# A change to a kernel

A Trainium2 kernel in raw Bass. Each change is traced through the code before it is run; then its result is given, and at the end why.

## The inputs

The reference program's inputs, by name, type and shape:

~~~text
x: float32 [8, 256, 256]
ctx_1024: float32 [8, 77, 256]
L0_attn_W_qkv: float32 [256, 768]
L0_attn_W_proj: float32 [256, 256]
L0_attn_b_proj: float32 [256]
L0_xattn_wq: float32 [256, 256]
L0_xattn_bq: float32 [256]
L0_xattn_wk: float32 [256, 256]
L0_xattn_bk: float32 [256]
L0_xattn_wv: float32 [256, 256]
L0_xattn_bv: float32 [256]
L0_xattn_wo: float32 [256, 256]
L0_xattn_bo: float32 [256]
L0_ffn_Wg: float32 [8, 256]
L0_ffn_W1: float32 [8, 682, 256]
L0_ffn_W2: float32 [8, 682, 256]
L0_ffn_W3: float32 [8, 256, 682]
L1_attn_ln_gamma: float32 [256]
L1_attn_ln_beta: float32 [256]
L1_attn_Wq: float32 [256, 1024]
L1_attn_Wk: float32 [256, 1024]
L1_attn_Wv: float32 [256, 1024]
L1_attn_Wo: float32 [1024, 256]
L1_xattn_Wv: float32 [16, 16]
L1_xattn_Wk: float32 [16, 16]
L1_xattn_Wq: float32 [16, 16]
L1_xattn_Wo: float32 [256, 256]
L1_xattn_bo: float32 [256]
L1_ffn_Wr: float32 [8, 256]
L1_ffn_W1: float32 [8, 1024, 256]
L1_ffn_b1: float32 [8, 1024]
L1_ffn_W2: float32 [8, 256, 1024]
L1_ffn_b2: float32 [8, 256]
~~~

## The kernel

This version passes the check below. Parts that the changes do not touch are left out, as marked.

~~~python
from contextlib import ExitStack
import concourse.bass as bass
from concourse import mybir
P = 128
ALU = mybir.AluOpType
ACT = mybir.ActivationFunctionType
AX = mybir.AxisListType
F32 = mybir.dt.float32
BF16 = mybir.dt.bfloat16
I32 = mybir.dt.int32
U32 = mybir.dt.uint32
B, S, D = 8, 256, 256
SC = 77
HEADS = 16
QT_N = S // P
DT = D // P
TILES = B * QT_N
# ... lines 18 to 21 left out
HALF_WINDOW = 64
MASKED = -1.0e30
EXPERTS = 8
TOP = 2
# ... lines 26 to 31 stand in the diff
              wq=None, wk=None, wv=None, wo=None, bq=None, bk=None, bv=None, bo=None,
              ctx_dram=None, x_landed=(), w_landed=(), route=None,
              other_loads=None, pending=None):
    X, ident, identb, neg_half, eps = env["X"], env["ident"], env["identb"], env["neg_half"], env["eps"]
# ... lines 36 to 47 left out
    NG = HEADS // HG
    UG = HG // G
    GP = dv // dh
    NT = NG // GP
    NF_OUT = NT + 1
# ... lines 53 to 69 left out
    NF, NK = len(fev), len(kev)
# ... lines 71 to 85 left out
    with ExitStack() as stack:
        def sb(n, shape, dt=F32):
            return stack.enter_context(nc.sbuf_tensor(f"{name}_{n}", shape, dt))
        used = []
        def sem(n):
            used.append(nc.alloc_semaphore(f"{name}_{n}"))
            return used[-1]
# ... lines 93 to 95 left out
        RING = 1 if route else 2
# ... lines 97 to 120 left out
        stats_done, var_done, rstd_done, xn_done = sem("stats"), sem("var"), sem("rstd"), sem("xn")
        ctx_landed = [sem("ctx0"), sem("ctx1")] if cross else None
        front_done, front_free = sem("front_done"), sem("front_free")
        keys_done, keys_free = sem("keys_done"), sem("keys_free")
        scores_done, max_done = sem("scores"), sem("max")
        exp_done, rtot_done, norm_done = sem("exp"), sem("rtot"), sem("norm")
        turned, turned_free = sem("turned"), [sem("turned_free0"), sem("turned_free1")]
        out_done, out_free = sem("out_done"), sem("out_free")
        init_done = sem("init")
        INITS = (2 if dh == 16 else 0) + (NB if windowed else 0)
        NO = NG + 1
        bias_done, veps_done, carried = sem("bias"), sem("veps"), sem("carried")
# ... lines 133 to 139 stand in the diff
            counts = sb("counts", [P, 2, QT_N, EXPERTS])
            place, picked = sb("place", [P, QT_N, EXPERTS]), sb("picked", [P, TOP, QT_N, EXPERTS])
            slot_f, slot_i = sb("slot_f", [P, TOP, QT_N]), sb("slot_i", [P, 2, QT_N, TOP], I32)
            apart, odds, first_gate = sb("apart", [P, QT_N]), sb("odds", [P, QT_N]), sb("first_gate", [P, QT_N])
            r_carrier = sb("r_carrier", [P, 1])
            r_carried, r_copied = sem("r_carried"), sem("r_copied")
            r_cell = sb("r_cell", [P, 1])
            r_init = sem("r_init")
            r_link = sem("r_link")
            r_var_done, r_veps_done, r_rstd_done, r_xn_done = (sem(n) for n in ("r_var", "r_veps", "r_rstd", "r_xn"))
            r_filled, r_emptied = sem("r_filled"), sem("r_emptied")
            both_done, apart_done, odds_done = sem("both"), sem("apart"), sem("odds")
            slot_done, scattered = sem("slot"), [sem("scattered0"), sem("scattered1")]
            LINKS = 15
# ... lines 154 to 162 left out
        def run(step, front, tail, eng):
            front(-1, 0)
            for i in range(NU - LOOK, NU):
                step("first", -1, 1, i)
            def batch(kind, b, par):
                for i in range(NU):
                    if kind != "last":
                        front(b, 1 - par, i)
                    step(kind, b, par, i)
            batch("start", 0, 0)
            with eng.Fori(0, B // 2 - 1) as pair:
                for par in (1, 0):
                    batch("mid", pair * 2 + 2 - par, par)
            batch("last", B - 1, 1)
            tail(B - 1, 1)
        with nc.Block() as block:
# ... lines 179 to 194 left out
            def _(eng):
                if not cross:
                    if other_loads:
                        other_loads(eng)
                    return
                def load(b, par, i):
                    if i is not None and i != 0:
                        return
                    if i is not None:
                        eng.wait_ge(front_done, count(NF, b - 1, f_at[("ct", 0)]))
                    eng.dma_start(ctx_in[0:SC, par, :], ctx_dram[bass.ds(b + 1, 1)].rearrange("a s d -> (a s) d")
                                  ).then_inc(ctx_landed[par], 16)
# ... lines 207 to 213 stand in the diff
                    for s, n in ((r_link, LINKS), (r_var_done, 1), (r_xn_done, 1), (r_copied, 3), (both_done, 1), (apart_done, 1), (slot_done, 1)):
                        eng.sem_inc(s, n)
                for s, n in ((stats_done, QT_N), (var_done, 1), (xn_done, QT_N), (keys_free, NK),
                             (max_done, NU), (rtot_done, NU),
                             (turned_free[1], NU // 2)):
                    eng.sem_inc(s, n)
                eng.sem_inc(out_free, 1)
# ... lines 221 to 323 left out
                def route_step(b, par, i):
# ... lines 325 to 327 left out
                    def linked(ins):
                        ins.then_inc(r_link, 1)
                        eng.wait_ge(r_link, count(LINKS, b, links[0]))
                        links[0] += 1
                    def carry(j):
                        eng.wait_ge(r_copied, count(3, b, j - 1))
                        eng.tensor_copy(r_carrier[:, :], eps[:, 0:1]).then_inc(r_copied, 1)
                    if i == 1:
                        eng.wait_ge(out_free, count(NF_OUT, b, NT))
# ... lines 337 to 343 left out
                        ins.then_inc(r_var_done, 1)
                    elif i == 2:
# ... lines 346 to 352 stand in the diff
                        eng.wait_ge(r_emptied, count(3, b, 1))
                        carry(2)
                        for q in range(QT_N):
                            ins = eng.max(top[:, q, :], logits[:, q, :])
                        linked(ins)
                        eng.tensor_tensor(apart[:, :], top[:, :, 1], top[:, :, 0], ALU.subtract).then_inc(apart_done, 1)
# ... lines 359 to 364 stand in the diff
                                                    index_f[:, :, k].unsqueeze(2).to_broadcast([P, QT_N, EXPERTS]), ALU.is_equal)
                        linked(ins)
                        eng.tensor_tensor(both[:, :, :], chosen[:, 0, :, :], chosen[:, 1, :, :], ALU.add).then_inc(both_done, 1)
# ... lines 368 to 374 stand in the diff
                        linked(eng.tensor_tensor(gate[:, :, 1], first_gate[:, :], odds[:, :], ALU.mult))
                        assert links[0] == 8
                    elif i == 7:
                        taken = route["taken"]
                        eng.wait_ge(r_emptied, count(3, b, 2))
                        for q in range(QT_N):
                            linked(eng.tensor_tensor(place[:, q, :], counts[:, 0, q, :], taken[:, :], ALU.add))
                            linked(eng.tensor_tensor(taken[:, :], counts[:, 1, q, :], taken[:, :], ALU.add))
                        linked(eng.tensor_tensor(picked[:, :, :, :], chosen[:, :, :, :],
# ... lines 384 to 390 stand in the diff
                        eng.sem_inc(slot_done, 1)
                def totals(nb, j):
# ... lines 393 to 395 left out
                def add_projection(b):
# ... lines 397 to 400 left out
                    eng.tensor_tensor(xb, xb, ps_o[:, :].rearrange("p (q d) -> p q d", q=QT_N), ALU.add
                                      ).then_inc(out_free, 1)
                def tail(b, par):
                    add_projection(b)
                    for i in range(NU):
                        route_step(b, par, i)
                    if route:
                        route["list_blocks"](eng)
# ... lines 409 to 508 left out
                def tail(b, par):
                    group_out(b, NG - 1)
                    for i in range(NU):
                        route_step(b, i)
# ... lines 513 to 584 left out
                def tail(b, par):
                    if route:
                        for i in range(NU):
                            route_step(b, par, i)
                        for j in range(QT_N * TOP):
                            send(b, par, j)
                        eng.wait_ge(scattered[0], B // 2 * 64 + 16)
                        eng.wait_ge(scattered[1], (B // 2 + 1) * 64)
                run(step, front, tail, eng)
            @block.tensor
            def _(eng):
# ... lines 596 to 760 left out
                def tail(b, par):
                    values(b, par, NG - 1)
                    projection(b)
                    for i in range(NU):
                        route_step(b, par, i)
                def projection(b):
                    eng.wait_ge(out_free, count(NF_OUT, b, NT - 1))
                    for q in range(QT_N):
                        for g in range(NT):
                            ins = eng.matmul(ps_o[:, q * D:(q + 1) * D], o_t[:, g, q * P:(q + 1) * P], wo[:, g, :],
                                             start=(g == 0), stop=(g == NT - 1))
                    ins.then_inc(out_done, 1)
# ... lines 773 to 779 stand in the diff
    PAIRS = HEADS // 2
    RING = 6
# ... lines 782 to 788 left out
    at = {ev: g for g, ev in enumerate(events)}
    on_scalar = [e[0] in "xq" for _, e in events]
    with ExitStack() as stack:
        def sb(n, shape, dt=F32):
            return stack.enter_context(nc.sbuf_tensor(f"{name}_{n}", shape, dt))
        used = []
        def sem(n):
            used.append(nc.alloc_semaphore(f"{name}_{n}"))
            return used[-1]
# ... lines 798 to 812 left out
        made = sem("made")
        taken_scalar, taken_vector = sem("taken_scalar"), sem("taken_vector")
        scores_done, max_done, exp_done = sem("scores"), sem("max"), sem("exp")
        rtot_done, norm_done, turned = sem("rtot"), sem("norm"), sem("turned")
        even_out, odd_out = sem("even_out"), sem("odd_out")
        values_done, o_out = sem("values"), sem("o_out")
        projected, added = sem("projected"), sem("added")
        def taken(eng, g):
# ... lines 821 to 826 left out
        steps = [(b, p) for b in range(B) for p in range(PAIRS)]
        def ahead(b, p, n):
# ... lines 829 to 840 stand in the diff
                        eng.wait_ge(stats_done, (b + 1) * QT_N)
                        for q in range(QT_N):
                            ins = eng.bn_aggr(mv[:, q, :], stats[:, q, :])
                        ins.then_inc(var_done, 1)
                    else:
                        eng.wait_ge(rstd_done, b + 1)
                        if b:
                            eng.wait_ge(made, at[b - 1, "x"] + 1)
# ... lines 849 to 851 left out
                def take(nb, e):
# ... lines 853 to 855 left out
                    eng.wait_ge(made, g + 1)
# ... lines 857 to 864 left out
                def maxima(b, p):
                    for k in range(2):
# ... lines 867 to 869 left out
                        eng.tensor_reduce(nmax[:, j % RING, :], src, AX.X, ALU.max, negate=True).then_inc(max_done, 1)
# ... lines 871 to 874 left out
                def add_projection(b):
                    eng.wait_ge(projected, b + 1)
# ... lines 877 to 884 stand in the diff
                        norm(b, part)
# ... lines 886 to 889 left out
                norm(1, 2)
# ... lines 891 to 897 stand in the diff
                        maxima(*ahead(b, p, 2))
# ... lines 899 to 901 left out
                    if b < B - 1:
                        for e in PLAN.get(p, []):
# ... lines 904 to 912 stand in the diff
            @block.scalar
            def _(eng):
                def take(nb, e):
# ... lines 916 to 918 left out
                    eng.wait_ge(made, g + 1)
# ... lines 920 to 962 left out
            def _(eng):
                def spread(b):
                    eng.wait_ge(var_done, b + 1)
                    eng.tensor_tensor(veps[:, :], mv[:, :, 1], eps[:, 0:QT_N], ALU.add).then_inc(veps_done, 1)
                    eng.wait_ge(veps_done, b + 1)
                    eng.tensor_tensor(rstd[:, :], veps[:, :], neg_half[:, 0:QT_N], ALU.pow).then_inc(rstd_done, 1)
                def normalise(b, p):
                    j = b * HEADS + 2 * p
                    eng.wait_ge(rtot_done, nth(b, p))
                    v = prob[:, j % RING:j % RING + 2, :, :].rearrange("p h q s -> p (h q) s")
# ... lines 973 to 988 stand in the diff
            def _(eng):
                for s, v in w_landed:
# ... lines 991 to 1087 left out
MAX_BLOCKS = TILES * TOP + EXPERTS
ROWS = TABLE_BLOCKS * P
LISTED = MAX_BLOCKS + 2
def expert_weights(nc, stack, name, columns, tiles, wa, wd, b1=None, b2=None):
    def sb(n, shape):
        return stack.enter_context(nc.sbuf_tensor(f"{name}_{n}", shape, F32))
    w = dict(up=[sb(f"w_up{i}", [P, DT, columns]) for i in range(2)],
             down=[sb(f"w_down{i}", [P, tiles, D]) for i in range(2)],
             b_up=[sb(f"b_up{i}", [P, tiles]) for i in range(2)] if b1 is not None else None,
             b_down=[sb(f"b_down{i}", [P, D]) for i in range(2)] if b1 is not None else None,
             landed=[nc.alloc_semaphore(f"{name}_weights{i}") for i in range(2)], loads=4 if b1 is not None else 2)
    def load(eng, e, par):
        landed = w["landed"][par]
        def one(d):
            return d[bass.ds(e, 1)].rearrange("a r c -> (a r) c")
        eng.dma_start(w["up"][par][:, :, :], one(wa).rearrange("(c p) h -> p c h", p=P)).then_inc(landed, 16)
        eng.dma_start(w["down"][par][:, :, :], one(wd).rearrange("(k p) d -> p k d", p=P)).then_inc(landed, 16)
        if b1 is not None:
            eng.dma_start(w["b_up"][par][:, :], one(b1)).then_inc(landed, 16)
# ... lines 1107 to 1132 stand in the diff
    blocks_i = tb("blocks_i", [P, EXPERTS], I32)
    base_i = tb("base_i", [P, EXPERTS + 1], I32)
    list_i = tb("list_i", [P, LISTED], I32)
# ... lines 1136 to 1140 left out
    link_v = nc.alloc_semaphore(f"{name}_link_v")
    def compute(eng):
        n = [0]
        def linked(ins):
            n[0] += 1
            ins.then_inc(link_v, 1)
            eng.wait_ge(link_v, n[0])
        linked(eng.tensor_tensor(tokens[:, :], route["taken"][:, :], env["regions"][:, :], ALU.subtract))
# ... lines 1149 to 1154 left out
        linked(eng.tensor_tensor_scan(cum_f[:, 1:EXPERTS + 1], env["ones"][:, 0:EXPERTS], blocks_f[:, :], 0.0,
                                      ALU.mult, ALU.add))
# ... lines 1157 to 1159 left out
        linked(eng.tensor_tensor(past[:, :, :], env["numbers"][:, 0:LISTED].unsqueeze(2).to_broadcast(shape),
                                 cum_f[:, 1:EXPERTS].unsqueeze(1).to_broadcast(shape), ALU.is_ge))
# ... lines 1162 to 1164 left out
        eng.tensor_tensor(list_i[:, :], list_f[:, :], env["numbers"][:, 0:LISTED], ALU.add)
    route["list_blocks"] = compute
    return dict(blocks=blocks_i, base=base_i, list=list_i, sems=[link_v])
# ... lines 1168 to 1173 left out
def moe(nc, name, env, gated, weights, listed, route=None):
# ... lines 1175 to 1177 left out
    used = list(listed["sems"])
    def sem(n):
        used.append(nc.alloc_semaphore(f"{name}_{n}"))
        return used[-1]
# ... lines 1182 to 1187 left out
    with ExitStack() as inner:
        def tb(n, shape, dt=F32):
            return inner.enter_context(nc.sbuf_tensor(f"{name}_{n}", shape, dt))
        table = route["table"]
        blocks_i, base_i, list_i = listed["blocks"], listed["base"], listed["list"]
        rows_landed, y_stored = sem("rows_landed"), sem("y_stored")
        ps_h = inner.enter_context(nc.psum_tensor(f"{name}_ps_h", [P, CHUNKS, 512], F32))
        ps_y = inner.enter_context(nc.psum_tensor(f"{name}_ps_y", [P, 512], F32))
# ... lines 1196 to 1202 stand in the diff
        y = tb("y", [P, D])
        rows_turned, rows_ready = sem("rows_turned"), sem("rows_ready")
        up_done, mid_done, hid_done = sem("up"), sem("mid"), sem("hid")
        down_done, y_done = sem("down"), sem("y")
        cleared, through = sem("cleared"), sem("through")
        def experts_loop(eng, body, after=None):
            def experts(pair):
                for par in range(2):
                    e = pair * 2 + par
                    count_e = eng.value_load(blocks_i[0:1, bass.ds(e, 1)], min_val=1, max_val=TILES)
                    base_e = eng.value_load(base_i[0:1, bass.ds(e, 1)], min_val=0, max_val=MAX_BLOCKS)
# ... lines 1214 to 1220 stand in the diff
            with eng.Fori(0, last if after else last + 1) as pair:
                experts(pair)
            if after:
                experts(last)
# ... lines 1225 to 1249 stand in the diff
                    eng.sem_inc(s, n)
                def turn_rows(n):
                    eng.wait_ge(rows_landed, (n + 1) * 16)
# ... lines 1253 to 1263 left out
                def down(n, par, c):
                    eng.wait_ge(hid_done, count(CHUNKS, n, c))
                    if c == 0:
                        eng.wait_ge(y_done, count(1, n - 1, 0))
# ... lines 1268 to 1270 left out
                    if c == CHUNKS - 1:
                        ins.then_inc(down_done, 1)
# ... lines 1273 to 1279 stand in the diff
                        up(n, par, c)
                    turn_rows(n + 1)
                    for c in range(CHUNKS):
                        down(n, par, c)
                experts_loop(eng, body)
            @block.scalar
            def _(eng):
                eng.preload_act_table(ACT.Silu if gated else ACT.Gelu)
                eng.sem_inc(rows_ready, 1)
                eng.sem_inc(mid_done if gated else hid_done, CHUNKS)
                def rows_out(n):
                    eng.wait_ge(rows_turned, count(1, n, 0))
# ... lines 1292 to 1298 stand in the diff
                            eng.wait_ge(hid_done, count(CHUNKS, n - 1, c))
                            if c < 2:
                                ins = eng.activation(mid[:, c, :], ps_h[:, c, 0:2 * P], ACT.Silu)
                            else:
                                eng.activation(mid[:, c, 0:P], ps_h[:, c, 0:P], ACT.Silu)
                                ins = eng.activation(mid[0:GATED_TAIL, c, P:2 * P],
                                                     ps_h[TAIL_AT:TAIL_AT + GATED_TAIL, c, P:2 * P], ACT.Silu)
                            ins.then_inc(mid_done, 1)
                    else:
                        eng.wait_ge(weights_landed[par], (pair + 1) * (16 * n_w))
                        eng.wait_ge(down_done, count(1, n - 1, 0))
                        for c in range(CHUNKS):
                            eng.wait_ge(up_done, count(CHUNKS, n, c))
                            for k in range(2):
                                ins = eng.activation(hid[:, c, k * P:(k + 1) * P], ps_h[:, c, k * P:(k + 1) * P], ACT.Gelu,
                                                     bias=b_up[par][:, 2 * c + k:2 * c + k + 1])
                            ins.then_inc(hid_done, 1)
                    rows_out(n + 1)
                experts_loop(eng, body)
            @block.vector
            def _(eng):
                if gated:
                    eng.sem_inc(hid_done, CHUNKS)
# ... lines 1322 to 1327 stand in the diff
                        ins = eng.tensor_tensor(hid[:, c, :], mid[:, c, :], ps_h[:, c, 2 * P:4 * P], ALU.mult)
                    else:
                        eng.tensor_tensor(hid[:, c, 0:P], mid[:, c, 0:P], ps_h[:, c, 2 * P:3 * P], ALU.mult)
# ... lines 1331 to 1349 stand in the diff
OUT_NAME = "out_0_dram"
def decoder(nc, a):
    with ExitStack() as stack:
        def sb(n, shape, dt=F32):
            return stack.enter_context(nc.sbuf_tensor(n, shape, dt))
        def sem(n):
            return nc.alloc_semaphore(n)
        X = sb("X", [P, TILES, D])
# ... lines 1358 to 1360 left out
        neg_half, eps = sb("neg_half", [P, QT_N]), sb("eps", [P, QT_N])
        env = dict(X=X, ident=ident, identb=identb, hmask16=hmask16, hmask64=hmask64, wmask=wmask, neg_half=neg_half, eps=eps)
# ... lines 1363 to 1371 stand in the diff
        wo1, bo1, bv1 = sb("wo1", [P, DT, D]), sb("bo1", [P, D]), sb("bv1", [P, D])
        bq1, bq1s, bk1 = sb("bq1", [P, DT]), sb("bq1s", [P, DT]), sb("bk1", [P, DT])
        wr0, wr1 = sb("wr0", [P, DT, EXPERTS]), sb("wr1", [P, DT, EXPERTS])
        wq3, wk3, wv3 = sb("wq3", [P, DT, D]), sb("wk3", [P, DT, D]), sb("wv3", [P, DT, D])
        wo3, bo3 = sb("wo3", [P, DT, D]), sb("bo3", [P, D])
        wq2, wk2, wv2, wo2 = sb("wq2", [P, DT, 1024]), sb("wk2", [P, DT, 1024]), sb("wv2", [P, DT, 1024]), sb("wo2", [P, 8, D])
        w2_landed = sem("w2_landed")
        gamma, beta = sb("gamma", [P, DT]), sb("beta", [P, DT])
# ... lines 1380 to 1389 stand in the diff
            @block.vector
            def _(eng):
                for m in (wq3, wk3, wv3):
                    eng.memset(m[:, :, :], 0.0).then_inc(cleared, 1)
                eng.memset(zero[:, :, :], 0.0).then_inc(cleared, 1)
            @block.gpsimd
            def _(eng):
                n = [0]
                def linked(ins):
                    n[0] += 1
                    ins.then_inc(consts, 1)
                    eng.wait_ge(consts, n[0])
# ... lines 1402 to 1405 left out
                for m, w in ((hmask16, 16), (hmask64, 64)):
                    linked(eng.memset(m[:, :], 1.0))
                    linked(eng.affine_select(out=m[:, :], in_=m[:, :], compare_op=ALU.is_ge, fill=0.0, base=0,
                                             pattern=[[-w, P // w]], channel_multiplier=1))
                    linked(eng.affine_select(out=m[:, :], in_=m[:, :], compare_op=ALU.is_ge, fill=0.0, base=w - 1,
                                             pattern=[[w, P // w]], channel_multiplier=-1))
                linked(eng.memset(wmask[:, :, :], 0.0))
                for q in range(QT_N):
                    apart = q * (P - HALF_WINDOW)
                    m = wmask[:, q, :]
                    for sign in (1, -1):
                        linked(eng.affine_select(out=m, in_=m, compare_op=ALU.is_ge, fill=MASKED,
                                                 base=HALF_WINDOW - sign * apart, pattern=[[sign, S - HALF_WINDOW]],
                                                 channel_multiplier=-sign))
                linked(eng.memset(neg_half[:, :], -0.5))
                linked(eng.memset(eps[:, :], LN_EPS))
                linked(eng.memset(ones[:, :], 1.0))
                linked(eng.affine_select(out=before[:, :], in_=ones[:, :], compare_op=ALU.is_gt, fill=0.0,
# ... lines 1424 to 1429 stand in the diff
            @block.scalar
            def _(eng):
                for dst, w in ((wq0, "wq0"), (wk0, "wk0"), (wv0, "wv0"), (wo0, "wo0")):
                    eng.dma_start(dst[:, :, :], tiled(a[w])).then_inc(w0_landed, 16)
                eng.dma_start(bo0[:, :], a["bo0"].unsqueeze(0).to_broadcast([P, D])).then_inc(w0_landed, 16)
            @block.sync
            def _(eng):
                eng.dma_start(X[:, 0:QT_N, :], x_v[:, 0:QT_N, :]).then_inc(x_first, 16)
                eng.dma_start(X[:, QT_N:TILES, :], x_v[:, QT_N:TILES, :]).then_inc(x_rest, 16)
        def later_loads(eng):
            def column(dst, v, s):
                eng.dma_start(dst[:, :], v.rearrange("(t p) -> p t", p=P), allow_slow_non_contiguous=True).then_inc(s, 16)
            def row(dst, v, s):
                eng.dma_start(dst[:, :], v.unsqueeze(0).to_broadcast([P, D])).then_inc(s, 16)
# ... lines 1444 to 1447 left out
            row(bv1, a["bv1"], w1_landed)
            row(bo1, a["bo1"], w1_landed)
# ... lines 1450 to 1456 stand in the diff
            column(gamma, a["gamma"], ln_landed)
            column(beta, a["beta"], ln_landed)
            for dst, w in ((wq3, "wq3"), (wk3, "wk3"), (wv3, "wv3")):
                for h in range(HEADS):
                    r = h % 8 * 16
                    eng.dma_start(dst[r:r + 16, h // 8, h * 16:(h + 1) * 16], a[w]).then_inc(w3_landed, 16)
# ... lines 1463 to 1470 stand in the diff
            @block.scalar
            def _(eng):
                eng.wait_ge(w1_landed, W1)
                eng.activation(bq1s[:, :], bq1[:, :], ACT.Copy, scale=16 ** -0.5).then_inc(bias_scaled, 1)
                eng.wait_ge(bias_scaled, 1)
# ... lines 1476 to 1480 left out
        with ExitStack() as inner:
            weights = expert_weights(nc, inner, "L0f", GATED_COLUMNS, GATED_TILES, a["w12_0"], a["w3_0"])
            listed = block_list(nc, inner, "L0r", env, routes[0])
            attention(nc, "L0x", env, dh=16, cross=True, q_scale=16 ** -0.5, wq=wq1, wk=wk1, wv=wv1, wo=wo1, bq=bq1s,
# ... lines 1485 to 1496 stand in the diff
            attention(nc, "L1x", env, dh=16, cross=True, q_scale=D ** -0.5, wq=wq3, wk=wk3, wv=wv3, wo=wo3, bo=bo3,
# ... lines 1498 to 1520 stand in the diff
    from concourse.bass_utils import run_bass_kernel_spmd
    i = {k: np.asarray(v) for k, v in inputs.items()}
# ... lines 1523 to 1525 left out
    for at, tail_at, w in ((0, TAIL_AT, i["L0_ffn_W1"]), (full, 0, i["L0_ffn_W2"])):
# ... lines 1527 to 1554 left out
~~~

## The check

Each version is built for the chip and then run in the instruction-level simulator with its race detector on. The run must end, and the outputs must be finite and agree with the reference within bounds. A version can fail by a data race, a semaphore race, a deadlock, NaN or inf, wrong values, a read of memory that it has not written, or a refusal by the build. The simulator fills memory that was never written with NaN and refuses most reads of bytes that still belong to an earlier tile. The race detector takes semaphore waits and drains, with what follows from them, as order. Queue order serves between TensorE's matmuls and transposes, except in the row-tile case below; on another engine it does not order a compute instruction's write after an earlier compute instruction's read, whatever the distance. It also counts as data races, when nothing orders them, two engines on one PSUM bank and 32-partition quadrant, reads included; two matmuls from different row tiles of one tiling mode into one bank and quadrant; and two Pool instructions in which different Q7 cores both read or both write the same 16 partitions, the cores being counted from each operand's start partition. A wait on an engine's compute instruction covers its earlier compute instructions. Most reads of SBUF or PSUM bytes last written under another tensor's name are refused, padding included.

## Change 1, to the kernel above

~~~diff
--- before.py
+++ after.py
@@ -26,6 +26,8 @@
 REGION = TILES
 SPARES = QT_N * TOP + 1
 TABLE_BLOCKS = EXPERTS * REGION + SPARES
+TOKENS = B * S
+TOKEN, GATE, FIRST_EXPERT, ROW = D, D + 1, D + 3, D + 4
 def count(per_batch, b, j):
     return (b + 1) * per_batch + j + 1
 def attention(nc, name, env, dh, windowed=False, cross=False, affine=None, q_scale=1.0,
@@ -133,7 +135,7 @@
         if route:
             r_stats, r_mv = sb("r_stats", [P, QT_N, 6]), sb("r_mv", [P, QT_N, 2])
             r_veps, r_rstd = sb("r_veps", [P, QT_N]), sb("r_rstd", [P, QT_N])
-            xr, xr_t = sb("xr", [P, 2, QT_N, D]), sb("xr_t", [P, DT, S])
+            xr, xr_t = sb("xr", [P, 2, QT_N, ROW]), sb("xr_t", [P, DT, S])
             logits, top = sb("logits", [P, QT_N, EXPERTS]), sb("top", [P, QT_N, 8])
             index, index_f = sb("index", [P, QT_N, 8], U32), sb("index_f", [P, QT_N, TOP])
             chosen, both = sb("chosen", [P, TOP, QT_N, EXPERTS]), sb("both", [P, QT_N, EXPERTS])
@@ -207,7 +209,16 @@
                 def step(kind, b, par, i):
                     if kind == "start" and i == 1 and other_loads:
                         other_loads(eng)
-                run(step, lambda b, par, i=None: load(b, par, i), lambda b, par: None, eng)
+                    if route and kind in ("mid", "last") and i == 2:
+                        keep(b - 1)
+                def keep(b):
+                    eng.wait_ge(out_free, count(NF_OUT, b, NT))
+                    eng.dma_start(route["sums"].rearrange("(t p) d -> p t d", p=P)[:, bass.ds(b * QT_N, QT_N), :],
+                                  X[:, bass.ds(b * QT_N, QT_N), :]).then_inc(route["kept"], 16)
+                def tail(b, par):
+                    if route:
+                        keep(b)
+                run(step, lambda b, par, i=None: load(b, par, i), tail, eng)
             @block.vector
             def _(eng):
                 if route:
@@ -346,7 +357,7 @@
                         eng.wait_ge(r_rstd_done, count(1, b, 0))
                         eng.wait_ge(scattered[par], 32 * (b - par) + (64 if par else 16))
                         for q in range(QT_N):
-                            ins = eng.tensor_scalar(xr[:, par, q, :], X[:, bass.ds(b * QT_N + q, 1), :].rearrange("p a d -> p (a d)"),
+                            ins = eng.tensor_scalar(xr[:, par, q, 0:D], X[:, bass.ds(b * QT_N + q, 1), :].rearrange("p a d -> p (a d)"),
                                                     r_mv[:, q, 0:1], r_rstd[:, q:q + 1], ALU.subtract, ALU.mult)
                         ins.then_inc(r_xn_done, 1)
                     elif i == 5:
@@ -359,6 +370,8 @@
                         for q in range(QT_N):
                             ins = eng.max_index(index[:, q, :], top[:, q, :], logits[:, q, :])
                         linked(ins)
+                        eng.tensor_copy(xr[:, par, :, FIRST_EXPERT], index[:, :, 0])
+                        eng.tensor_copy(xr[:, par, :, TOKEN], route["from_end"][:, bass.ds(b * QT_N, QT_N)])
                         linked(eng.tensor_copy(index_f[:, :, :], index[:, :, 0:TOP]))
                         for k in range(TOP):
                             ins = eng.tensor_tensor(chosen[:, k, :, :], route["experts"][:, :].unsqueeze(1).to_broadcast([P, QT_N, EXPERTS]),
@@ -368,7 +381,7 @@
                         assert links[0] == 5
                     elif i == 6:
                         eng.wait_ge(odds_done, count(1, b, 0))
-                        gate = route["gate"][:, bass.ds(b * QT_N, QT_N), :]
+                        gate = xr[:, par, :, GATE:GATE + TOP]
                         linked(eng.tensor_scalar(first_gate[:, :], odds[:, :], 1.0, None, ALU.add))
                         linked(eng.reciprocal(first_gate[:, :], first_gate[:, :]))
                         eng.tensor_copy(gate[:, :, 0], first_gate[:, :])
@@ -384,7 +397,6 @@
                                                  place[:, :, :].unsqueeze(1).to_broadcast([P, TOP, QT_N, EXPERTS]), ALU.mult))
                         linked(eng.tensor_reduce(slot_f[:, :, :], picked[:, :, :, :], AX.X, ALU.add))
                         by_token = slot_f[:, :, :].rearrange("p k t -> p t k")
-                        eng.tensor_copy(route["slot"][:, bass.ds(b * QT_N, QT_N), :], by_token)
                         eng.wait_ge(scattered[par], 32 * (b - par) + (64 if par else 16))
                         linked(eng.tensor_copy(slot_i[:, par, :, :], by_token))
                         assert links[0] == LINKS
@@ -773,7 +785,7 @@
                 run(step, front, tail, eng)
         nc.clear_and_free_semaphores(used)
         nc.all_engine_barrier()
-def attention_wide(nc, name, env, wq, wk, wv, wo, affine, q_scale, w_landed, pending):
+def attention_wide(nc, name, env, wq, wk, wv, wo, affine, q_scale, w_landed, x_dram, x_back):
     X, ident, neg_half, eps = env["X"], env["ident"], env["neg_half"], env["eps"]
     gamma, beta = affine
     DH = 64
@@ -829,12 +841,16 @@
             i = b * PAIRS + p + n
             return steps[i] if i < len(steps) else None
         with nc.Block() as block:
+            @block.sync
+            def _(eng):
+                for b in range(B):
+                    eng.dma_start(X[:, b * QT_N:(b + 1) * QT_N, :], x_dram[:, b * QT_N:(b + 1) * QT_N, :]).then_inc(x_back[b], 16)
             @block.vector
             def _(eng):
                 def norm(b, part):
                     tiles = range(b * QT_N, (b + 1) * QT_N)
                     if part == 0:
-                        eng.wait_ge(pending["added"], (b + 1) * QT_N)
+                        eng.wait_ge(x_back[b], 16)
                         for q, t in enumerate(tiles):
                             eng.bn_stats(stats[:, q, :], X[:, t, :]).then_inc(stats_done, 1)
                     elif part == 1:
@@ -877,8 +893,6 @@
                     xb = X[:, b * QT_N:(b + 1) * QT_N, :]
                     eng.tensor_tensor(xb, xb, ps_o[:, :].rearrange("p (q d) -> p q d", q=QT_N), ALU.add).then_inc(added, 1)
                 for b in range(2):
-                    for t in range(b * QT_N, (b + 1) * QT_N):
-                        pending["add"](eng, t)
                     for part in range(3):
                         if part == 2 and b == 1:
                             break
@@ -891,7 +905,7 @@
                 for e in FIRST_REST:
                     take(0, e)
                 totals(0, 0)
-                for i, (b, p) in enumerate(steps):
+                for b, p in steps:
                     if ahead(b, p, 1):
                         totals(*ahead(b, p, 1))
                     if ahead(b, p, 2):
@@ -904,9 +918,6 @@
                             take(b + 1, e)
                     if p == PROJECT_AT and b:
                         add_projection(b - 1)
-                    t = 2 * QT_N + i - 1
-                    if 2 * QT_N <= t < TILES:
-                        pending["add"](eng, t)
                     if b + 2 < B and p in (4, 5, 6):
                         norm(b + 2, p - 4)
                 add_projection(B - 1)
@@ -973,16 +984,11 @@
                     r = rtot[:, j % RING:j % RING + 2, :].rearrange("p h q -> p (h q)")
                     eng.tensor_tensor(v, v, r.unsqueeze(2).to_broadcast([P, 2 * QT_N, S]), ALU.mult).then_inc(norm_done, 1)
                 for b in range(2):
-                    for t in range(b * QT_N, (b + 1) * QT_N):
-                        pending["gather"](eng, t)
-                for b in range(2):
                     spread(b)
                 normalise(0, 0)
-                for i, (b, p) in enumerate(steps):
+                for b, p in steps:
                     if ahead(b, p, 1):
                         normalise(*ahead(b, p, 1))
-                    if 2 * QT_N + i < TILES:
-                        pending["gather"](eng, 2 * QT_N + i)
                     if b + 2 < B and p == 5:
                         spread(b + 2)
             @block.tensor
@@ -1107,26 +1113,6 @@
             eng.dma_start(w["b_down"][par][:, :], b2[bass.ds(e, 1), :].to_broadcast([P, D])).then_inc(landed, 16)
     w["load"] = load
     return w
-def combination(nc, stack, name, X, route):
-    gate, slot, table = route["gate"], route["slot"], route["table"]
-    ring = 2 * QT_N
-    got = stack.enter_context(nc.sbuf_tensor(f"{name}_got", [P, ring, TOP, D], F32))
-    gathered = [nc.alloc_semaphore(f"{name}_gathered{i}") for i in range(ring)]
-    first_added, added = nc.alloc_semaphore(f"{name}_first_added"), nc.alloc_semaphore(f"{name}_added")
-    def gather(eng, t):
-        if t >= ring:
-            eng.wait_ge(added, t - ring + 1)
-        for k in range(TOP):
-            eng.indirect_dma_start(got[:, t % ring, k, :], None, table,
-                                   bass.IndirectOffsetOnAxis(ap=slot[:, t, k:k + 1], axis=0)).then_inc(gathered[t % ring], 16)
-    def add(eng, t):
-        eng.wait_ge(gathered[t % ring], (t // ring + 1) * 16 * TOP)
-        for k, s in enumerate((first_added, added)):
-            eng.scalar_tensor_tensor(out=X[:, t, :], in0=got[:, t % ring, k, :], scalar=gate[:, t, k:k + 1],
-                                     in1=X[:, t, :], op0=ALU.mult, op1=ALU.add).then_inc(s, 1)
-            if k == 0:
-                eng.wait_ge(first_added, t + 1)
-    return dict(gather=gather, add=add, added=added, sems=[*gathered, first_added, added])
 def block_list(nc, stack, name, env, route):
     def tb(n, shape, dt=F32):
         return stack.enter_context(nc.sbuf_tensor(f"{name}_{n}", shape, dt))
@@ -1196,7 +1182,13 @@
         ps_x = inner.enter_context(nc.psum_tensor(f"{name}_ps_x", [P, 512], F32))
         w_up, w_down, b_up, b_down = (weights[k] for k in ("up", "down", "b_up", "b_down"))
         weights_landed = weights["landed"]
-        rows = tb("rows", [P, D])
+        rows = tb("rows", [P, ROW])
+        about = tb("about", [P, ROW - D])
+        from_end, token = tb("from_end", [P, 1]), tb("token", [P, 1], I32)
+        parts, gate = tb("parts", [P, TOP]), tb("gate", [P, 1])
+        plain_y = None if gated else tb("plain_y", [P, D])
+        turn, carried = tb("turn", [P, 1]), sem("carried")
+        about_taken, linked_v = sem("about_taken"), sem("linked_v")
         rows_t = tb("rows_t", [P, DT, P])
         mid = tb("mid", [P, CHUNKS, 2 * P]) if gated else None
         hid = tb("hid", [P, CHUNKS, 2 * P])
@@ -1214,7 +1206,7 @@
                     with eng.Fori(0, count_e) as i:
                         n = nc.s_assert_within(base_e + i, 0, MAX_BLOCKS - 1, skip_runtime_bounds_check_because=
                                                "the experts' block counts sum to MAX_BLOCKS at most")
-                        body(n, par, pair, e * REGION + i)
+                        body(n, par, pair, e * REGION + i, e)
                     if after and pair is not last:
                         after(e, par)
             last = EXPERTS // 2 - 1
@@ -1225,25 +1217,40 @@
         with nc.Block() as block:
             @block.sync
             def _(eng):
-                eng.sem_inc(y_stored, 16)
                 def load(n):
                     at = eng.value_load(list_i[0:1, bass.ds(n, 1)], min_val=0, max_val=TABLE_BLOCKS - 1)
                     eng.dma_start(rows[:, :], table[bass.ds(at * P, P), :]).then_inc(rows_landed, 16)
                 load(0)
                 eng.wait_ge(rows_turned, count(1, 0, 0))
+                eng.wait_ge(about_taken, count(1, 0, 0))
                 load(1)
-                def body(n, par, pair, place):
+                def body(n, par, pair, place, e):
                     eng.wait_ge(rows_turned, count(1, n + 1, 0))
+                    eng.wait_ge(about_taken, count(1, n + 1, 0))
                     load(n + 2)
                     eng.wait_ge(y_done, count(1, n, 0))
-                    at = nc.s_assert_within(place, 0, TABLE_BLOCKS - SPARES - 1, skip_runtime_bounds_check_because=
-                                            "an expert has REGION blocks at most")
-                    eng.dma_start(table[bass.ds(at * P, P), :], y[:, :]).then_inc(y_stored, 16)
+                    eng.sem_inc(through, 1)
                 experts_loop(eng, body, after=lambda e, par: weights["load"](eng, e + 2, par))
                 last = eng.value_load(base_i[0:1, EXPERTS:EXPERTS + 1], min_val=EXPERTS, max_val=MAX_BLOCKS)
-                eng.wait_ge(y_stored, (last + 1) * 16)
                 eng.wait_ge(rows_landed, (last + 2) * 16)
                 eng.sem_inc(through, 1)
+            @block.gpsimd
+            def _(eng):
+                eng.dma_start(table[(TABLE_BLOCKS - 1) * P:TABLE_BLOCKS * P, :], route["zero"][:, 0, :]).then_inc(y_stored, 16)
+                eng.wait_ge(route["kept"], 16 * B)
+                eng.memset(turn[:, :], 0.0).then_inc(carried, 1)
+                def carry(n):
+                    eng.wait_ge(carried, n + 1)
+                    eng.tensor_tensor(turn[:, :], env["eps"][:, 0:1], env["eps"][:, 0:1], ALU.add).then_inc(carried, 1)
+                def body(n, par, pair, place, e):
+                    eng.wait_ge(y_done, count(1, n, 0))
+                    carry(n)
+                    eng.indirect_dma_start(route["sums"], bass.IndirectOffsetOnAxis(ap=token[:, 0:1], axis=0), y[:, :], None,
+                                           bounds_check=TOKENS - 1, oob_is_err=False, compute_op=ALU.add).then_inc(y_stored, 16)
+                experts_loop(eng, body)
+                last = eng.value_load(base_i[0:1, EXPERTS:EXPERTS + 1], min_val=EXPERTS, max_val=MAX_BLOCKS)
+                eng.wait_ge(y_stored, (last + 1) * 16)
+                carry(last)
             @block.tensor
             def _(eng):
                 for s, n in ((rows_turned, 1), (up_done, CHUNKS), (down_done, 1)):
@@ -1273,7 +1280,7 @@
                 turn_rows(0)
                 if gated:
                     eng.wait_ge(cleared, 1)
-                def body(n, par, pair, place):
+                def body(n, par, pair, place, e):
                     eng.wait_ge(weights_landed[par], (pair + 1) * (16 * n_w))
                     eng.wait_ge(rows_ready, count(1, n, 0))
                     for c in range(CHUNKS):
@@ -1292,7 +1299,7 @@
                     eng.activation(rows_t[:, :, :], ps_x[:, 0:D].rearrange("p (c s) -> p c s", c=DT),
                                    ACT.Copy).then_inc(rows_ready, 1)
                 rows_out(0)
-                def body(n, par, pair, place):
+                def body(n, par, pair, place, e):
                     if gated:
                         for c in range(CHUNKS):
                             eng.wait_ge(up_done, count(CHUNKS, n, c))
@@ -1322,6 +1329,29 @@
                     eng.memset(hid[:, CHUNKS - 1, P:2 * P], 0.0).then_inc(cleared, 1)
                     eng.wait_ge(cleared, 1)
                 eng.sem_inc(y_done, 1)
+                eng.sem_inc(about_taken, 1)
+                LINKS = 2 if gated else 3
+                def linked(ins, n, k):
+                    ins.then_inc(linked_v, 1)
+                    eng.wait_ge(linked_v, n * LINKS + k + 1)
+                def take_about(n):
+                    eng.wait_ge(rows_landed, (n + 1) * 16)
+                    eng.tensor_copy(about[:, :], rows[:, D:ROW]).then_inc(about_taken, 1)
+                def token_and_gate(n, place, e):
+                    eng.wait_ge(about_taken, count(1, n, 0))
+                    eng.wait_ge(y_stored, (n + 1) * 16)
+                    at = nc.s_assert_within(place, 0, TABLE_BLOCKS - SPARES - 1, skip_runtime_bounds_check_because=
+                                            "an expert has REGION blocks at most")
+                    expert = route["experts"][:, bass.ds(e, 1)]
+                    eng.tensor_scalar(from_end[:, :], env["row_numbers"][:, bass.ds(at, 1)], route["taken"][:, bass.ds(e, 1)],
+                                      about[:, TOKEN - D:TOKEN - D + 1], ALU.is_lt, ALU.mult)
+                    for k, op in enumerate((ALU.is_equal, ALU.not_equal)):
+                        ins = eng.tensor_scalar(parts[:, k:k + 1], about[:, FIRST_EXPERT - D:FIRST_EXPERT - D + 1], expert,
+                                                about[:, GATE - D + k:GATE - D + k + 1], op, ALU.mult)
+                    linked(ins, n, 0)
+                    eng.tensor_scalar(token[:, :], from_end[:, :], -1.0, float(TOKENS), ALU.mult, ALU.add)
+                    linked(eng.tensor_tensor(gate[:, :], parts[:, 0:1], parts[:, 1:2], ALU.add), n, 1)
+                take_about(0)
                 def gate_hidden(n, c):
                     eng.wait_ge(mid_done, count(CHUNKS, n, c))
                     if c < 2:
@@ -1331,19 +1361,21 @@
                         ins = eng.tensor_tensor(hid[0:GATED_TAIL, c, P:2 * P], mid[0:GATED_TAIL, c, P:2 * P],
                                                 ps_h[0:GATED_TAIL, c, P:2 * P], ALU.mult)
                     ins.then_inc(hid_done, 1)
-                def body(n, par, pair, place):
+                def body(n, par, pair, place, e):
                     if gated:
                         eng.wait_ge(down_done, count(1, n - 1, 0))
                         for c in range(CHUNKS):
                             gate_hidden(n, c)
                     else:
                         eng.wait_ge(weights_landed[par], (pair + 1) * (16 * n_w))
+                    token_and_gate(n, place, e)
+                    take_about(n + 1)
                     eng.wait_ge(down_done, count(1, n, 0))
-                    eng.wait_ge(y_stored, (n + 1) * 16)
-                    if gated:
-                        eng.tensor_copy(y[:, :], ps_y[:, 0:D]).then_inc(y_done, 1)
-                    else:
-                        eng.tensor_tensor(y[:, :], ps_y[:, 0:D], b_down[par][:, :], ALU.add).then_inc(y_done, 1)
+                    made = ps_y[:, 0:D]
+                    if not gated:
+                        linked(eng.tensor_tensor(plain_y[:, :], made, b_down[par][:, :], ALU.add), n, 2)
+                        made = plain_y[:, :]
+                    eng.tensor_scalar(y[:, :], made, gate[:, 0:1], None, ALU.mult).then_inc(y_done, 1)
                 experts_loop(eng, body)
     nc.clear_and_free_semaphores(used)
     nc.all_engine_barrier()
@@ -1363,9 +1395,10 @@
         before, ones = sb("before", [P, P]), sb("ones", [P, P])
         numbers, regions = sb("numbers", [P, LISTED]), sb("regions", [P, EXPERTS])
         env.update(ones=ones, numbers=numbers, regions=regions)
-        zero = sb("zero", [P, 1, D])
+        zero = sb("zero", [P, 1, ROW])
+        row_numbers, from_end = sb("row_numbers", [P, TABLE_BLOCKS]), sb("from_end", [P, TILES])
+        env.update(row_numbers=row_numbers)
         taken = [sb(f"taken{i}", [P, EXPERTS]) for i in range(2)]
-        gate, slot = sb("gate", [P, TILES, TOP]), sb("slot", [P, TILES, TOP], I32)
         wq0, wk0, wv0 = sb("wq0", [P, DT, D]), sb("wk0", [P, DT, D]), sb("wv0", [P, DT, D])
         wo0, bo0 = sb("wo0", [P, DT, D]), sb("bo0", [P, D])
         wq1, wk1, wv1 = sb("wq1", [P, DT, D]), sb("wk1", [P, DT, D]), sb("wv1", [P, DT, D])
@@ -1380,10 +1413,11 @@
         consts, cleared, x_first, x_rest = sem("consts"), sem("cleared"), sem("x_first"), sem("x_rest")
         w0_landed, w1_landed, w3_landed = sem("w0_landed"), sem("w1_landed"), sem("w3_landed")
         wr_landed, ln_landed = sem("wr_landed"), sem("ln_landed")
-        bias_scaled, zeroed, stored = sem("bias_scaled"), sem("zeroed"), sem("stored")
-        table = nc.dram_tensor("expert_table", [ROWS, D], F32, kind="Internal").ap()
+        bias_scaled, zeroed = sem("bias_scaled"), sem("zeroed")
+        kept, x_back = [sem(f"kept{i}") for i in range(2)], [sem(f"x_back{b}") for b in range(B)]
+        table = nc.dram_tensor("expert_table", [ROWS, ROW], F32, kind="Internal").ap()
+        sums0 = nc.dram_tensor("sums0", [TOKENS, D], F32, kind="Internal").ap()
         x_v = a["x"].rearrange("b (q p) d -> p (b q) d", p=P)
-        out_v = a["out"].rearrange("b (q p) d -> p (b q) d", p=P)
         def tiled(w):
             return w.rearrange("(t p) n -> p t n", p=P)
         with nc.Block() as block:
@@ -1424,6 +1458,10 @@
                                          base=0, pattern=[[1, P]], channel_multiplier=-1))
                 linked(eng.iota(numbers[:, :], pattern=[[1, LISTED]], base=0, channel_multiplier=0,
                                 allow_small_or_imprecise_dtypes=True))
+                linked(eng.iota(row_numbers[:, :], pattern=[[P, TABLE_BLOCKS]], base=0, channel_multiplier=1,
+                                allow_small_or_imprecise_dtypes=True))
+                linked(eng.iota(from_end[:, :], pattern=[[-P, TILES]], base=TOKENS, channel_multiplier=-1,
+                                allow_small_or_imprecise_dtypes=True))
                 for m in (regions, *taken):
                     linked(eng.iota(m[:, :], pattern=[[REGION * P, EXPERTS]], base=0, channel_multiplier=0,
                                     allow_small_or_imprecise_dtypes=True))
@@ -1450,7 +1488,7 @@
             for dst, w in ((wq2, "wq2"), (wk2, "wk2"), (wv2, "wv2"), (wo2, "wo2")):
                 eng.dma_start(dst[:, :, :], tiled(a[w])).then_inc(w2_landed, 16)
             eng.wait_ge(cleared, 4)
-            eng.dma_start(table[0:ROWS - SPARES * P, :].rearrange("(k p) d -> p k d", p=P), zero[:, :, :].to_broadcast([P, ROWS // P - SPARES, D])
+            eng.dma_start(table[0:ROWS - SPARES * P, :].rearrange("(k p) d -> p k d", p=P), zero[:, :, :].to_broadcast([P, ROWS // P - SPARES, ROW])
                           ).then_inc(zeroed, 16)
             for dst, w in ((wr0, "wr0"), (wr1, "wr1")):
                 eng.dma_start(dst[:, :, :], tiled(a[w])).then_inc(wr_landed, 16)
@@ -1463,8 +1501,9 @@
             eng.dma_start(wo3[:, :, :], tiled(a["wo3"])).then_inc(w3_landed, 16)
             row(bo3, a["bo3"], w3_landed)
         W0, W1, W3 = 5 * 16, 8 * 16, (3 * HEADS + 2) * 16
-        routes = [dict(wr=wr, taken=t, experts=numbers[:, 0:EXPERTS], before=before, ones=ones, gate=gate, slot=slot,
-                       table=table, zero=zero, zeroed=((zeroed, 16),)) for wr, t in ((wr0, taken[0]), (wr1, taken[1]))]
+        routes = [dict(wr=wr, taken=t, experts=numbers[:, 0:EXPERTS], before=before, ones=ones, from_end=from_end,
+                       table=table, zero=zero, zeroed=((zeroed, 16),), sums=sums, kept=k)
+                  for wr, t, sums, k in ((wr0, taken[0], sums0, kept[0]), (wr1, taken[1], a["out"].rearrange("b s d -> (b s) d"), kept[1]))]
         attention(nc, "L0a", env, dh=16, windowed=True, q_scale=16 ** -0.5, wq=wq0, wk=wk0, wv=wv0, wo=wo0, bo=bo0,
                   x_landed=((x_first, 16), (x_rest, 16)), w_landed=((w0_landed, W0),), other_loads=later_loads)
         with nc.Block() as block:
@@ -1485,12 +1524,8 @@
                       bk=bk1, bv=bv1, bo=bo1, ctx_dram=a["ctx"], w_landed=((w1_landed, W1), (wr_landed, 32)),
                       route=routes[0], other_loads=first_experts(weights))
             moe(nc, "L0f", env, True, weights, listed, route=routes[0])
-        with ExitStack() as inner:
-            pending = combination(nc, inner, "L0c", X, routes[0])
-            attention_wide(nc, "L1a", env, wq2, wk2, wv2, wo2, (gamma, beta), 1 / 8,
-                           ((w2_landed, 64), (ln_landed, 32)), pending)
-            nc.clear_and_free_semaphores(pending["sems"])
-            nc.all_engine_barrier()
+        attention_wide(nc, "L1a", env, wq2, wk2, wv2, wo2, (gamma, beta), 1 / 8, ((w2_landed, 64), (ln_landed, 32)),
+                       sums0.rearrange("(t p) d -> p t d", p=P), x_back)
         with ExitStack() as inner:
             weights = expert_weights(nc, inner, "L1f", PLAIN_TILES * P, PLAIN_TILES, a["w1_1"], a["w2_1"], a["b1_1"], a["b2_1"])
             listed = block_list(nc, inner, "L1r", env, routes[1])
@@ -1498,23 +1533,6 @@
                       ctx_dram=a["ctx"], w_landed=((w3_landed, W3),), route=routes[1],
                       other_loads=first_experts(weights))
             moe(nc, "L1f", env, False, weights, listed, route=routes[1])
-        with ExitStack() as inner:
-            last = combination(nc, inner, "L1c", X, routes[1])
-            with nc.Block() as block:
-                @block.gpsimd
-                def _(eng):
-                    for t in range(TILES):
-                        last["gather"](eng, t)
-                @block.vector
-                def _(eng):
-                    for t in range(TILES):
-                        last["add"](eng, t)
-                @block.sync
-                def _(eng):
-                    for t in range(TILES):
-                        eng.wait_ge(last["added"], t + 1)
-                        eng.dma_start(out_v[:, t, :], X[:, t, :]).then_inc(stored, 16)
-                    eng.wait_ge(stored, 16 * TILES)
 def kernel(**inputs):
     import numpy as np
     import concourse.bacc as bacc
~~~

### Trace

1. The hunks in order.
 - New constants: TOKENS=2048, TOKEN=256, GATE=257, FIRST_EXPERT=259, ROW=260. `xr` widens to ROW.
 - The cross attention's sync queue gains `keep` (X to `sums`, semaphore `kept`).
 - Route steps write token, first expert and gates into `xr`; the `gate` and `slot` stores go.
 - `attention_wide` loses `pending` and reloads X by 8 DMAs on `x_back[b]`. `combination` is removed.
 - `moe`: `rows` widens, small tiles are added, sync no longer stores y, and a gpsimd block scatters with an add. Vector computes token and gate.
 - Decoder: wider `zero` and table, plus `row_numbers`, `from_end` and `sums0`. The final combination block is gone.

2. Is every batch kept once? `run` gives mid batches b = pair*2+2-par = 1..6 and last b = 7, so `keep(b - 1)` covers 0..6 and the tail covers 7. That is 8 DMAs, matching `eng.wait_ge(route["kept"], 16 * B)` = 128. Each waits `out_free` at `count(NF_OUT, b, NT)`, the value vector itself waits for in route step 1 before using X. The scalar side of `out_free` is left out. The printed add is `.then_inc(out_free, 1)`, and no printed line of this attention writes X[b] after it.

3. Can the sync wait hold up a context load? Context b+1 is loaded at i=0 of batch b, before `keep(b-1)` at i=2. Route step 1 for the preceding batch needs the same projection. No cycle appears in the printed lines.

4. The `xr` record. Columns 0:D are written after `eng.wait_ge(scattered[par], ...)`, and columns 256..259 later in the same batch. FIRST_EXPERT and TOKEN are followed by a `linked` copy, the gates by further links, and `slot_done` is raised after the last link. A wait on a later vector instruction covers these. Token code is 2048-128t-p, which is 2048 minus the row. For b=3, q=1, p=5: t=7, code 1147, row 901 = 3*256+128+5. The layout agrees with `"(t p) d -> p t d"`. The body of `send` is left out.

5. Widths of the table. `zero` is [P,1,260], broadcast to [P,128,260], and covers blocks 0..127. The moe primer writes block 132 from `route["zero"][:, 0, :]`, 260 on both sides. List padding continues expert 7's region (112 + its blocks, +1), so the last prefetches do not meet block 132.

6. `rows` now has two readers. `about_taken` starts at 1 and `take_about(0)` makes it 2 = `count(1, 0, 0)`, so `load(1)` follows both readers. In sync body n the target is n+3, reached by vector's `take_about(n + 1)`. That waits rows_landed (n+2)*16, from a load issued before body n. For n=0: load(1) is out, take_about(1) makes 3, load(2) goes. For n=last-1, load(last+1) is the (last+2)th, matching the closing wait. With at most one row load outstanding, partial DMA counts cannot mix.

7. Is `about` overwritten under its readers? The from_end op and both parts ops precede `linked(ins, n, 0)`, which waits for the last of them, and take_about(n+1) comes afterwards. `about_taken` is waited before reading. `from_end` and `parts` are read before link 1's wait, so their next writes are ordered. Link counts are n*2+1, n*2+2 for gated and n*3+1..3 for plain, all consecutive.

8. `token`, `gate`, `plain_y` and `y` against the scatter. y_stored is 16 after the primer. Body n waits (n+1)*16, meaning primer plus n scatters: 16 at n=0, 96 at n=5. Scatter n is issued after `y_done` n+2, starting from 1. So token n+1 cannot be written before scatter n landed. That scatter followed y(n), whose instruction read gate and plain_y, so those rewrites are ordered too. The final wait (last+1)*16 covers all `last` scatters.

9. Could two accumulates overlap in `sums`? The Trainium skill's DMA page warns that an accumulate reads and later writes its destination, so another accumulate in between is lost unless the earlier semaphore is waited for. Here y(n+1) waits on scatter n, and scatter n+1 waits on y(n+1). The plain writes of `keep` are awaited by `kept` before the loop.

10. The same page says destination indices must be unique within one DMA. One block holds one expert, and a token's two experts differ. Rows at or past `taken[e]` give is_lt = 0, hence token 2048, beyond `bounds_check=TOKENS - 1` with `oob_is_err=False`. This also masks the first layer's records, still in the table in the second.

11. Gates. `about` offsets are 0 token, 1 and 2 gates, 3 first expert. The equal branch gives gate 0 and the unequal one gate 1. Row number at*128+p is compared with e*2048 + count, the form `taken` has from its iota base. All values are small exact integers in fp32.

12. Operand legality. `tensor_scalar` takes [P,1] pointers, both fp32 here, so of one dtype, as the VectorE page requires. All start on partition 0. `taken` and `experts` are used as pointer scalars at a register offset. The printed kernel uses register offsets for tensor inputs, and nothing printed forbids this for a scalar. The accumulating DMA is issued from gpsimd, the engine that supports it. An int32 output of 2048 minus an integer is exact.

13. gpsimd `carry`: the memset makes 1, carry(n) waits n+1 and raises to n+2. carry(last) waits last+1, which is met. `turn` writes are chained, and each core stays on its own partitions.

14. Removed waits. Weight reload after an expert still follows `y_done` on sync, and y follows the plain_y read of `b_down`. `ps_y` reads also precede y_done. Each x_back[b] is met by one DMA, and norm(b, 0) waits 16 before reading X. sums0 is final after gpsimd's last y_stored wait and the barrier. The earlier X reads by `keep` are awaited through `kept`. For layer 1 the same y_stored wait ends the output.

15. Space. The cross phase grows by a few hundred bytes per partition (row_numbers 532, from_end 64, xr 64, zero 16, less gate and slot at 256). The 8192-byte `got` ring is gone. Semaphores grow by about ten.

16. Weighing. No race, hang or wrong index appears. The riskiest new access is the accumulate scatter into `sums`, closed by `eng.wait_ge(y_stored, (n + 1) * 16)` together with the `kept` wait. What remains is the register-offset pointer scalars and the left-out lines for `send` and `out_free`. The forecast is a pass.

Verdict before the run: it passes the check (chance of passing: 77 in 100).

### Result

The version passed the check. It also gave the right result on a Trainium2 chip.

## Why change 1 passed

A near version failed with a data race:

~~~text
RaceCondition: Single-core race (core 0)
WRITE(L0f_w_down0) without proper synchronization with prior op READ(L0f_w_down0) which is PE instruction #2369, but this WRITE is only synchronized with PE instructions through #2368. The current op is SDMA packets on HWDGE queue of SP (qSPDynamicHW) engines 0,1,2,3,4,5,6,7,8,9,10,11,12,13,14,15 (#98 on engine 0).
Prior Instruction I-6306 :  PE Matmult wait:S[L0f_y]>=R[PE_tmp_6298] out=[dt.float32@L0f_ps_y_set:[[512, 128], [1, 256]]] in=[dt.float32@L0f_w_down0_set:[[1536, 128], [1, 256]], dt.float32@L0f_hid_set:[[768, 128], [1, 128]]] start_tensor_calc=True stop_tensor_calc=False tile_size=(128, 128) tile_position=(0, 0) 
[cut]
~~~

From that version to this one:

~~~diff
--- before.py
+++ after.py
@@ -1229,4 +1229,6 @@
                     eng.wait_ge(about_taken, count(1, n + 1, 0))
                     load(n + 2)
+                    eng.wait_ge(y_done, count(1, n, 0))
+                    eng.sem_inc(through, 1)
                 experts_loop(eng, body, after=lambda e, par: weights["load"](eng, e + 2, par))
                 last = eng.value_load(base_i[0:1, EXPERTS:EXPERTS + 1], min_val=EXPERTS, max_val=MAX_BLOCKS)
~~~

The easy place to break was the weight reload. The change removes sync's store of `y`. The old `eng.wait_ge(y_done, count(1, n, 0))` ordered that store, and it also held back `after`, which calls `weights["load"](eng, e + 2, par)` on the same queue. The new body keeps the wait, now followed by `eng.sem_inc(through, 1)`.

It asks for `y_done` at n+2. The initial increment gives 1, and the `y` instructions of blocks 0 to n give n+1 more. Vector makes y(n) only after `down_done` at `count(1, n, 0)`, so every down matmul of block n has finished reading the weights.

The near version lacks both lines. Its sync body then waits only for `rows_turned` and `about_taken`, and on the tensor queue `turn_rows(n + 1)` stands before the `down` calls. The message fits exactly: the DMA writing `L0f_w_down0` is ordered through PE #2368, but not after #2369. That matmul reads `L0f_w_down0` into `L0f_ps_y` and waits on `L0f_y`, the `c == 0` case of `down`. That #2368 belongs to `turn_rows` is likely.

The deciding rule, from the code and the message, is that a buffer's reload by a DMA needs a wait that covers its last reader, when that reader is a matmul. What the `through` increment serves is not printed.

The trace in hindsight. The forecast was right. Step 14 decided it: "Weight reload after an expert still follows `y_done` on sync" is the very line whose absence raced in the near version, though the step gives it one clause and leaves the link through `down_done` unsaid. Step 16 ranked the scatter as riskier.

Recounted: `keep` gives 8 DMAs and 128; block 132 is the last of 133; `got` was 8192 bytes.

Steps 2 and 4 noted left-out lines. Step 5 on list padding rested on left-out lines without saying so. The pass settles for the checker, and the right chip result supports, the doubts about register-offset pointer scalars in step 12 and about `send` and `out_free`.

To carry over. When a store is removed from a queue that also reloads a double buffer, check whether the store's wait was what ordered the reload after the buffer's last matmul, and that the wait stays.
